# A change to a kernel

A Trainium2 kernel in Tile for eight cores. Each change is traced through the code before it is run; then its result is given, and at the end why.

## The inputs

From the reference program:

~~~python
kernel_name = 'mk_seq_postln_d1_jaxref_r4_20a0b9'
_drawn_inputs = setup_float32
def setup_float32(seed: int=0):
    np.random.seed(seed)
    _w = jnp.asarray
    def _L0_attn_setup():
        import jax, jax.numpy as jnp
        import numpy as np
        HIDDEN = 512
        KEY = 512
        EPS = 1e-05
        key = jax.random.key(0)
        k1, k2, k3 = jax.random.split(key, 3)
        B, S = (4, 512)
        x = jax.random.normal(k1, (B, S, HIDDEN), dtype=jnp.float32)
        bq = 1.0 / np.sqrt(HIDDEN)
        qkv = jax.random.uniform(k2, (HIDDEN, KEY * 3), minval=-bq, maxval=bq, dtype=jnp.float32)
        bo = 1.0 / np.sqrt(KEY)
        o_proj = jax.random.uniform(k3, (KEY, HIDDEN), minval=-bo, maxval=bo, dtype=jnp.float32)
        gamma = jnp.ones((HIDDEN,), dtype=jnp.float32)
        beta = jnp.zeros((HIDDEN,), dtype=jnp.float32)
        return {'x': x, 'qkv': qkv, 'o_proj': o_proj, 'gamma': gamma, 'beta': beta}
    _L0_attn_in = _L0_attn_setup()
    def _L0_ffn_setup():
        import jax, jax.numpy as jnp
        import numpy as np
        TOP_K = 2
        key = jax.random.key(0)
        ks = jax.random.split(key, 5)
        B, S, D, INTER, E = (4, 512, 512, 512, 8)
        x = jax.random.normal(ks[0], (B, S, D), dtype=jnp.float32)
        w1 = jax.random.normal(ks[1], (INTER, D), dtype=jnp.float32) * (1.0 / np.sqrt(D))
        w3 = jax.random.normal(ks[2], (INTER, INTER), dtype=jnp.float32) * (1.0 / np.sqrt(INTER))
        w2 = jax.random.normal(ks[3], (D, INTER), dtype=jnp.float32) * (1.0 / np.sqrt(INTER))
        wr = jax.random.normal(ks[4], (E, D), dtype=jnp.float32) * (1.0 / np.sqrt(D))
        return {'x': x, 'w1': w1, 'w3': w3, 'w2': w2, 'wr': wr}
    _L0_ffn_in = _L0_ffn_setup()
    _d = {'L0_attn_x': _L0_attn_in['x'], 'L0_attn_qkv': _L0_attn_in['qkv'], 'L0_attn_o_proj': _L0_attn_in['o_proj'], 'L0_attn_gamma': _L0_attn_in['gamma'], 'L0_attn_beta': _L0_attn_in['beta'], 'L0_ffn_w1': _L0_ffn_in['w1'], 'L0_ffn_w3': _L0_ffn_in['w3'], 'L0_ffn_w2': _L0_ffn_in['w2'], 'L0_ffn_wr': _L0_ffn_in['wr']}
    _x0 = _d['L0_attn_x']
    _d['L0_attn_x'] = jax.random.normal(jax.random.fold_in(jax.random.key(0), 1), (4, 2048, 512), dtype=_x0.dtype)
    del _x0
    return _d
def setup_float32(seed=0):
    import zlib
    import numpy as np
    out = dict(_drawn_inputs(seed))
    spreads = {'L0_attn_gamma': (1.0, 0.6), 'L0_attn_beta': (0.0, 0.504)}
    factors = {'L0_attn_qkv': 3.067, 'L0_attn_o_proj': 2.912, 'L0_ffn_w1': 8.0, 'L0_ffn_wr': 8.0}
    for name, (base, spread) in spreads.items():
        noise = np.random.default_rng([zlib.crc32(name.encode()), seed]).standard_normal(out[name].shape)
        drawn = base * np.exp(spread * noise) if base else spread * noise
        out[name] = jnp.asarray(drawn.astype(out[name].dtype))
    for name, factor in factors.items():
        out[name] = (out[name] * factor).astype(out[name].dtype)
    return out
def setup_inputs():
    return {k: jnp.asarray(v).astype(jnp.bfloat16) for k, v in setup_float32(0).items()}
~~~

## The kernel

This version passes the check below.

~~~python
import math
from contextlib import ExitStack
import numpy as np
import concourse.bass as bass
from concourse import masks, mybir
from concourse.libnrt import get_dma_mask_from_physical, logical_to_physical_core_id
F32 = mybir.dt.float32
BF16 = mybir.dt.bfloat16
ACT = mybir.ActivationFunctionType
ALU = mybir.AluOpType
AX = mybir.AxisListType
ENG = mybir.EngineType
P = 128
NS = 8
EPS = 1e-5
NEG = -1e30
CHIP = [list(range(8))]
def input_shard_spec():
    blk = ("hbm", ("core_a", "core_b"))
    return {
        "L0_attn_x": (("core_a", "core_b"), None, None),
        "L0_attn_o_proj": (None, "hbm"),
        "L0_ffn_w1": blk,
        "L0_ffn_w3": blk,
        "L0_ffn_w2": blk,
    }
def _mask_table():
    t = np.zeros((2, P, 2 * P), np.float32)
    s = np.arange(P)
    t[:, :, :P] = np.where(s[None, :] <= s[:, None], 0.0, NEG)
    t[0, :, P:] = NEG
    return t
def kernel(tc, ins, outs):
    nc = tc.nc
    out = outs[0]
    x = ins["L0_attn_x"]
    qkv, wo = ins["L0_attn_qkv"], ins["L0_attn_o_proj"]
    gam, bet = ins["L0_attn_gamma"], ins["L0_attn_beta"]
    w1, w3, w2, wr = (ins["L0_ffn_" + n] for n in ("w1", "w3", "w2", "wr"))
    isq = 1.0 / math.sqrt(512.0)
    table = nc.inline_tensor(_mask_table(), name="mask_table")
    par_sp = nc.sync.partition_id() % 2
    pid_pool = nc.gpsimd.partition_id()
    with ExitStack() as st:
        const = st.enter_context(tc.sbuf_pool(name="const", bufs=1))
        wk = st.enter_context(tc.sbuf_pool(name="wk", bufs=2))
        sm = st.enter_context(tc.sbuf_pool(name="sm", bufs=4))
        dr = st.enter_context(tc.tile_pool(name="dr", bufs=1, space=bass.MemoryType.DRAM))
        ps_s = st.enter_context(tc.psum_pool(name="ps_s", bufs=4))
        ps_t = st.enter_context(tc.psum_pool(name="ps_t", bufs=2))
        ps_m = st.enter_context(tc.psum_pool(name="ps_m", bufs=2))
        ident = const.tile([P, P], BF16, name="ident")
        masks.make_identity(nc, ident[:])
        nhalf = const.tile([P, 4], F32, name="nhalf")
        nc.gpsimd.memset(nhalf[:], -0.5)
        wqk = const.tile([P, 4, 1024], BF16, name="wqk")
        qv = qkv.rearrange("(b p) n -> p b n", p=P)
        xs = const.tile([P, 16, 512], BF16, name="xs")
        xr = x[0].rearrange("(j two q) f -> two q j f", two=2, q=P)
        xd = xs[:].rearrange("p (j two) f -> p two j f", two=2)
        def xload(w, j0, n):
            sel = par_sp if w == 0 else 1 - par_sp
            nc.sync.dma_start(xd[:, w, j0:j0 + n, :],
                              xr[bass.ds(sel, 1), :, j0:j0 + n, :].rearrange("o q j f -> q (o j) f"))
        nc.scalar.dma_start(wqk[:, :, 0:512], qv[:, :, 0:512])
        xload(0, 0, 2)
        xload(1, 0, 2)
        nc.scalar.dma_start(wqk[:, :, 512:1024], qv[:, :, 512:1024])
        g4 = const.tile([P, 4], BF16, name="g4")
        b4 = const.tile([P, 4], BF16, name="b4")
        nc.scalar.dma_start(g4[:], gam.rearrange("(b p) -> p b", p=P))
        nc.scalar.dma_start(b4[:], bet.rearrange("(b p) -> p b", p=P))
        xload(0, 2, 2)
        xload(1, 2, 2)
        wvn = const.tile([P, 512], BF16, name="wvn")
        nc.gpsimd.dma_start(wvn[:], qkv.rearrange("(b p) n -> b p n", p=P)[bass.ds(pid_pool // 2, 1), :, 1024:1536]
                            .rearrange("o p n -> p (o n)"))
        won = const.tile([P, 4, 256], BF16, name="won")
        nc.scalar.dma_start(won[:], wo.rearrange("(b p) n -> p b n", p=P))
        wn = const.tile([P, 3, 2, P], BF16, name="wn")
        for k, w in enumerate((w1, w3, w2)):
            nc.scalar.dma_start(wn[:, k], w.rearrange("(b p) n -> p b n", p=P))
        mask = const.tile([P, 2 * P], BF16, name="mask")
        nc.gpsimd.dma_start(mask[:], table[bass.ds(pid_pool % 2, 1)].rearrange("o p f -> p (o f)"))
        xload(0, 4, 2)
        xload(1, 4, 2)
        xload(0, 6, 2)
        xload(1, 6, 2)
        wrs = const.tile([8, 512], BF16, name="wrs")
        nc.scalar.dma_start(wrs[:], wr[:, :])
        iota8 = const.tile([P, 8], F32, name="iota8")
        nc.gpsimd.iota(iota8[:], [[1, 8]], base=0, channel_multiplier=0,
                       allow_small_or_imprecise_dtypes=True)
        frecv = const.tile([P, 8, 32], F32, name="frecv")
        nc.gpsimd.memset(frecv[:], 0.0)
        gf = const.tile([P, 4], F32, name="gf")
        gs = const.tile([P, 4], F32, name="gs")
        wqT = const.tile([P, 4, 512], BF16, name="wqT")
        wkT = const.tile([P, 4, 512], BF16, name="wkT")
        mm = const.tile([P, 4, 512], BF16, name="mm")
        dsb = const.tile([P, 4], BF16, name="dsb")
        csb = const.tile([P, 4], F32, name="csb")
        zs = const.tile([P, 16, 512], BF16, name="zs")
        zT = const.tile([P, 4, 2048], BF16, name="zT")
        yT = const.tile([P, 4, 1024], BF16, name="yT")
        wsh = const.tile([P, 4, 256], BF16, name="wsh")
        wall = const.tile([P, 8, 4, 256], BF16, name="wall")
        wvT = const.tile([P, 4, P], BF16, name="wvT")
        bbc = const.tile([P, 4, P], BF16, name="bbc")
        bo = const.tile([P, 512], F32, name="bo")
        xb = const.tile([P, NS, 512], F32, name="xb")
        x1 = const.tile([P, NS, 512], BF16, name="x1")
        x1T = const.tile([P, 4, NS * P], BF16, name="x1T")
        ot = const.tile([P, NS, 512], BF16, name="ot")
        wrT = const.tile([P, 4, 8], BF16, name="wrT")
        gate = const.tile([P, NS, 8], BF16, name="gate")
        lgs = const.tile([P, NS, 8], F32, name="lgs")
        h1 = const.tile([P, 4, NS * P], BF16, name="h1")
        fs = const.tile([P, 32], F32, name="fs")
        recv = dr.tile([NS, 7, P, 512], BF16, name="recv")
        def wfull(k, b):
            return wall[:, 2 * b:2 * b + 2, k, :]
        def wcols(k, b, c):
            return wall[:, 2 * b + c // 2, k, (c % 2) * P:(c % 2 + 1) * P]
        def transpose512(dst, src):
            for c2 in range(2):
                pt = ps_t.tile([P, 2, 4, P], BF16, name="pt")
                for ci in range(2):
                    for b in range(4):
                        c = 2 * c2 + ci
                        nc.tensor.transpose(pt[:, ci, b, :], src[:, b, c * P:(c + 1) * P], ident[:])
                nc.scalar.copy(dst[:, 2 * c2:2 * c2 + 2, :], pt[:].rearrange("p a b q -> p a (b q)"))
        def fold_qk():
            for i in range(4):
                pm = ps_m.tile([P, 512], F32, name="pm")
                for k in range(4):
                    nc.tensor.matmul(pm[:], lhsT=wqT[:, k, i * P:(i + 1) * P], rhs=wkT[:, k, :],
                                     start=k == 0, stop=k == 3)
                nc.scalar.activation(mm[:, i, :], pm[:], ACT.Identity, scale=gs[:, i:i + 1])
        def fold_c():
            pd = ps_s.tile([P, 4], F32, name="s")
            for k in range(4):
                for i in range(4):
                    nc.tensor.matmul(pd[:, k:k + 1], lhsT=wqk[:, i, k * P:(k + 1) * P], rhs=b4[:, i:i + 1],
                                     start=i == 0, stop=i == 3)
            nc.vector.tensor_scalar(dsb[:], pd[:], isq, None, ALU.mult)
            pc = ps_s.tile([P, 4], F32, name="s")
            for j in range(4):
                for k in range(4):
                    nc.tensor.matmul(pc[:, j:j + 1], lhsT=wkT[:, k, j * P:(j + 1) * P], rhs=dsb[:, k:k + 1],
                                     start=k == 0, stop=k == 3)
            nc.vector.tensor_tensor(csb[:], pc[:], gf[:], ALU.mult)
        def prep_blocks():
            pt = ps_t.tile([P, 4, P], BF16, name="pt")
            for v in range(4):
                nc.tensor.transpose(pt[:, v, :], wvn[:, v * P:(v + 1) * P], ident[:])
            nc.scalar.copy(wvT[:], pt[:])
            pt = ps_t.tile([P, 3, 2, P], BF16, name="pt")
            for k in range(3):
                for b in range(2):
                    nc.tensor.transpose(pt[:, k, b, :], wn[:, k, b, :], ident[:])
            nc.scalar.copy(wsh[:, 1:4, :], pt[:].rearrange("p k b q -> p k (b q)"))
            pw = ps_m.tile([P, 256], F32, name="pm")
            for v in range(4):
                nc.tensor.matmul(pw[:], lhsT=wvT[:, v, :], rhs=won[:, v, :], start=v == 0, stop=v == 3)
            nc.scalar.copy(wsh[:, 0, :], pw[:])
        mvs = {}
        def ln_stats(h):
            mv = sm.tile([P, 4, 2], F32, name="mv")
            rs = sm.tile([P, 4], F32, name="rs")
            for t in range(4):
                stt = sm.tile([P, 6], F32, name="stt")
                nc.vector.bn_stats(stt[:], xs[:, 4 * h + t, :])
                nc.vector.bn_aggr(mv[:, t, :], stt[:])
            nc.gpsimd.tensor_scalar(rs[:], mv[:, :, 1], EPS, None, ALU.add)
            nc.gpsimd.tensor_tensor(rs[:], rs[:], nhalf[:], ALU.pow)
            mvs[h] = (mv, rs)
        def ln_z(h):
            mv, rs = mvs[h]
            for t in range(4):
                nc.vector.tensor_scalar(zs[:, 4 * h + t, :], xs[:, 4 * h + t, :], mv[:, t, 0:1], rs[:, t:t + 1],
                                        ALU.subtract, ALU.mult)
        def z_transpose(j):
            pt = ps_t.tile([P, 4, 2, P], BF16, name="pt")
            for t in range(2):
                for b in range(4):
                    nc.tensor.transpose(pt[:, b, t, :], zs[:, 2 * j + t, b * P:(b + 1) * P], ident[:])
            nc.scalar.copy(zT[:, :, j * 256:(j + 1) * 256], pt[:].rearrange("p b t q -> p b (t q)"))
        def yproj(g):
            for jb in range(4):
                py = ps_m.tile([P, 256], F32, name="pm")
                for i in range(4):
                    rhs = zT[:, i, g * 512:(g + 1) * 512].rearrange("p (j w q) -> p j w q", w=2, q=P)[:, :, 0, :]
                    nc.tensor.matmul(py[:], lhsT=mm[:, i, jb * P:(jb + 1) * P], rhs=rhs, start=i == 0, stop=i == 3)
                nc.scalar.activation(yT[:, jb, g * 256:(g + 1) * 256], py[:], ACT.Identity,
                                     scale=gf[:, jb:jb + 1], bias=csb[:, jb:jb + 1])
        S = {}
        def scores(j):
            nk = (2 * j + 2) * P
            nch = (nk + 511) // 512
            mx = sm.tile([P, 4], F32, name="mx")
            ss = []
            for c in range(nch):
                lo, hi = c * 512, min(nk, c * 512 + 512)
                s = ps_s.tile([P, 512], F32, name="s")
                last = c == nch - 1
                for b in range(4):
                    nc.tensor.matmul(s[:, 0:hi - lo], lhsT=yT[:, b, j * P:(j + 1) * P], rhs=zT[:, b, lo:hi],
                                     start=b == 0, stop=b == 3 and not last)
                if last:
                    nc.tensor.matmul(s[:, hi - lo - 256:hi - lo], lhsT=ident[:], rhs=mask[:],
                                     start=False, stop=True)
                nc.vector.reduce_max(mx[:, c:c + 1], s[:, 0:hi - lo], axis=AX.X)
                ss.append((s, lo, hi))
            S[j] = dict(ss=ss, mx=mx, nch=nch)
        def expo(j):
            d = S[j]
            nch = d["nch"]
            nm = sm.tile([P, 1], F32, name="nm")
            nc.vector.tensor_reduce(nm[:], d["mx"][:, 0:nch], axis=AX.X, op=ALU.max, negate=True)
            pr = wk.tile([P, 2048], BF16, name="pr")
            l4 = sm.tile([P, 4], F32, name="l4")
            for c, (s, lo, hi) in enumerate(d["ss"]):
                nc.scalar.activation(pr[:, lo:hi], s[:, 0:hi - lo], ACT.Exp, bias=nm[:], scale=1.0,
                                     accum_out=l4[:, c:c + 1])
            d.update(pr=pr, l4=l4)
        def ptrans(j):
            d = S[j]
            prT = wk.tile([P, 16, P], BF16, name="prT")
            nt = 2 * j + 2
            for t0 in range(0, nt, 8):
                n = min(8, nt - t0)
                pt = ps_t.tile([P, 8, P], BF16, name="pt")
                for t in range(n):
                    nc.tensor.transpose(pt[:, t, :], d["pr"][:, (t0 + t) * P:(t0 + t + 1) * P], ident[:])
                if t0 == 0:
                    nc.vector.tensor_copy(prT[:, t0:t0 + n, :], pt[:, 0:n, :])
                else:
                    nc.scalar.copy(prT[:, t0:t0 + n, :], pt[:, 0:n, :])
            d["prT"] = prT
        def av(j):
            d = S[j]
            nt = 2 * j + 2
            po = ps_m.tile([P, 4, P], F32, name="pm")
            for b in range(4):
                for t in range(nt):
                    nc.tensor.matmul(po[:, b, :], lhsT=zs[:, t, b * P:(b + 1) * P], rhs=d["prT"][:, t, :],
                                     start=t == 0, stop=t == nt - 1)
            ls = sm.tile([P, 1], F32, name="ls")
            nc.vector.reduce_sum(ls[:], d["l4"][:, 0:d["nch"]], axis=AX.X)
            ri = sm.tile([P, 1], F32, name="ri")
            nc.vector.reciprocal(ri[:], ls[:])
            oT = wk.tile([P, 4, P], BF16, name="oT")
            nc.vector.tensor_tensor(oT[:], po[:], gf[:].unsqueeze(2).to_broadcast([P, 4, P]), ALU.mult)
            d.update(oT=oT, ri=ri)
        def wvo(j):
            d = S[j]
            pu = ps_m.tile([P, 512], F32, name="pm")
            for b in range(4):
                nc.tensor.matmul(pu[:], lhsT=d["oT"][:, b, :], rhs=wfull(0, b), start=b == 0, stop=b == 3)
            u = wk.tile([P, 512], F32, name="u")
            nc.vector.scalar_tensor_tensor(u[:], pu[:], d["ri"][:], xb[:, j, :], ALU.mult, ALU.add)
            stt = sm.tile([P, 6], F32, name="stt")
            mv = sm.tile([P, 2], F32, name="mv2")
            nc.vector.bn_stats(stt[:], u[:])
            nc.vector.bn_aggr(mv[:], stt[:])
            rr = sm.tile([P, 2], F32, name="rr")
            nc.gpsimd.tensor_scalar(rr[:, 0:1], mv[:, 1:2], EPS, None, ALU.add)
            nc.gpsimd.tensor_scalar(rr[:, 1:2], mv[:, 1:2], 1.0 + EPS, EPS * EPS, ALU.mult, ALU.add)
            nc.gpsimd.tensor_tensor(rr[:], rr[:], nhalf[:, 0:2], ALU.pow)
            d.update(u=u, mv=mv, rr=rr)
        def norm(j):
            d = S[j]
            mv, rr, u = d["mv"], d["rr"], d["u"]
            nc.vector.tensor_scalar(x1[:, j, :], u[:], mv[:, 0:1], rr[:, 0:1], ALU.subtract, ALU.mult)
            nb = sm.tile([P, 1], F32, name="nb")
            nc.vector.tensor_scalar(nb[:], mv[:, 0:1], rr[:, 1:2], -1.0, ALU.mult, ALU.mult)
            nc.scalar.activation(ot[:, j, :], u[:], ACT.Identity, scale=rr[:, 1:2], bias=nb[:])
        def x1_transpose(j):
            pt = ps_t.tile([P, 4, P], BF16, name="pt")
            for b in range(4):
                nc.tensor.transpose(pt[:, b, :], x1[:, j, b * P:(b + 1) * P], ident[:])
            nc.vector.tensor_copy(x1T[:, :, j * P:(j + 1) * P], pt[:])
        def logits(j):
            pl = ps_m.tile([P, 8], F32, name="pm")
            for b in range(4):
                nc.tensor.matmul(pl[:], lhsT=x1T[:, b, j * P:(j + 1) * P], rhs=wrT[:, b, :],
                                 start=b == 0, stop=b == 3)
            nc.vector.tensor_copy(lgs[:, j, :], pl[:])
        def gates(g):
            js = slice(4 * g, 4 * g + 4)
            m8 = sm.tile([P, 4, 8], F32, name="m8")
            i8 = sm.tile([P, 4, 8], mybir.dt.uint32, name="i8")
            for t in range(4):
                nc.vector.max(m8[:, t, :], lgs[:, 4 * g + t, :])
                nc.vector.max_index(i8[:, t, :], m8[:, t, :], lgs[:, 4 * g + t, :])
            idf = sm.tile([P, 4, 2], F32, name="idf")
            nc.vector.tensor_copy(idf[:], i8[:, :, 0:2])
            df = sm.tile([P, 4], F32, name="df")
            nc.vector.tensor_tensor(df[:], m8[:, :, 0], m8[:, :, 1], ALU.subtract)
            th = sm.tile([P, 4], F32, name="th")
            nc.scalar.activation(th[:], df[:], ACT.Tanh, scale=0.5)
            gg = sm.tile([P, 4, 2], F32, name="gg")
            nc.vector.tensor_scalar(gg[:, :, 0], th[:], 0.5, 0.5, ALU.mult, ALU.add)
            nc.vector.tensor_scalar(gg[:, :, 1], th[:], -0.5, 0.5, ALU.mult, ALU.add)
            oh = sm.tile([P, 2, 4, 8], F32, name="oh")
            for k in range(2):
                nc.vector.tensor_tensor(oh[:, k], iota8[:].unsqueeze(1).to_broadcast([P, 4, 8]),
                                        idf[:, :, k:k + 1].to_broadcast([P, 4, 8]), ALU.is_equal)
                nc.vector.tensor_tensor(oh[:, k], oh[:, k], gg[:, :, k:k + 1].to_broadcast([P, 4, 8]), ALU.mult)
            nc.vector.tensor_tensor(gate[:, js, :], oh[:, 0], oh[:, 1], ALU.add)
        def ffn1(g):
            for ib in range(4):
                ph = ps_s.tile([P, 512], F32, name="s")
                for b in range(4):
                    nc.tensor.matmul(ph[:], lhsT=wcols(1, b, ib), rhs=x1T[:, b, g * 512:(g + 1) * 512],
                                     start=b == 0, stop=b == 3)
                nc.scalar.activation(h1[:, ib, g * 512:(g + 1) * 512], ph[:], ACT.Silu)
        def ffn2(j):
            ph = ps_s.tile([P, 512], F32, name="s")
            for b in range(4):
                nc.tensor.matmul(ph[:], lhsT=h1[:, b, j * P:(j + 1) * P], rhs=wfull(2, b),
                                 start=b == 0, stop=b == 3)
            h2 = wk.tile([P, 512], BF16, name="h2")
            nc.scalar.activation(h2[:], ph[:], ACT.Silu)
            S[j]["h2"] = h2
        facc = []
        def facc_add(j):
            if not facc:
                facc.append(ps_m.tile([P, 4, 8], F32, name="pm"))
            for b in range(4):
                nc.tensor.matmul(facc[0][:, b, :], lhsT=S[j]["h2"][:, b * P:(b + 1) * P], rhs=gate[:, j, :],
                                 start=j == 0 and b == 0, stop=j == NS - 1 and b == 3, skip_group_check=True)
        outr = out.rearrange("b (j two q) f -> b two j q f", two=2, q=P)
        def send(cc, arm, dst_ap, src_ap, sem):
            dst = logical_to_physical_core_id(arm.logical - arm.logical % 8)
            cc.remote_dma(dst_ap, src_ap, remote_sem=sem, pid=dst % 8, routing_id=arm.pa.rid,
                          dma_engine_mask=get_dma_mask_from_physical(arm.pa.phys, dst))
        def arrivals(arm):
            return sum(get_dma_mask_from_physical(logical_to_physical_core_id(arm.logical + r),
                                                  arm.pa.phys).bit_count() for r in range(1, 8))
        def gather(cc, j):
            for arm in tc.SwitchCoreId([ENG.Pool], n=128):
                me = arm.logical % 8
                if me:
                    if j < NS:
                        send(cc, arm, recv[j, me - 1], ot[:, j, :], cc.sems[j])
                    else:
                        send(cc, arm, frecv[:, me, :], fs[:], cc.sems[NS])
                    continue
                if j == 0:
                    cc.wait_entry_barrier(synchronizes=[recv[:], frecv[:]])
                    nc.gpsimd.dma_start(outr[0, 0, 0, 8:P], ot[8:P, 0, :])
                elif j < NS:
                    nc.gpsimd.dma_start(outr[0, 0, j], ot[:, j, :])
                if j > 0:
                    cc.wait_inc(cc.sems[j - 1], arrivals(arm), acquire=[recv[j - 1]])
                    nc.gpsimd.dma_start(outr[0, 1, j - 1], recv[j - 1, 0])
                    nc.gpsimd.dma_start(outr[1:4, :, j - 1], recv[j - 1, 1:7].rearrange("(b t) q f -> b t q f", t=2))
                if j == NS:
                    cc.wait_inc(cc.sems[NS], arrivals(arm), acquire=[frecv[:]])
        ordered = {ENG.PE, ENG.Activation, ENG.DVE}
        with tc.manual_schedule(engines=ordered):
            nc.scalar.activation(gs[:, 0:1], nhalf[:, 0:1], ACT.Exp)
            ln_stats(0)
            nc.vector.tensor_copy(gf[:], g4[:])
            nc.vector.tensor_scalar(gs[:], g4[:], isq, None, ALU.mult)
            transpose512(wqT, wqk[:, :, 0:512])
            transpose512(wkT, wqk[:, :, 512:1024])
            fold_qk()
            ln_z(0)
            ln_stats(1)
            fold_c()
            prep_blocks()
            with tc.collective(replica_groups=CHIP, shared_outs=[wall[:]], sems=1) as cc:
                inc = cc.remote_dma_broadcast_einops(
                    wall[:].rearrange("p r k c -> p r (k c)"), wsh[:].rearrange("p k c -> p (k c)"),
                    remote_sem=cc.sems[0], repeat="R p f -> S p R f")
                cc.wait_inc(cc.sems[0], inc, acquire=[wall[:]])
            z_transpose(0)
            z_transpose(1)
            yproj(0)
            ln_z(1)
            scores(0)
            z_transpose(2)
            z_transpose(3)
            yproj(1)
            expo(0)
            ptr = ps_m.tile([P, 4, 8], BF16, name="pm")
            for b in range(4):
                nc.tensor.transpose(ptr[:, b, :], wrs[:, b * P:(b + 1) * P], ident[0:8, 0:8])
            nc.vector.tensor_copy(wrT[:], ptr[:])
            nc.vector.tensor_copy(bbc[:], b4[:].unsqueeze(2).to_broadcast([P, 4, P]))
            with tc.collective(replica_groups=CHIP, shared_outs=[recv[:], frecv[:]], sems=NS + 1) as cc:
                for j in range(1, NS + 3):
                    if j < NS:
                        scores(j)
                    if 0 <= j - 1 < NS:
                        ptrans(j - 1)
                    if j < NS:
                        expo(j)
                    if j == 1:
                        ln_stats(2)
                        ln_z(2)
                        z_transpose(4)
                        z_transpose(5)
                        yproj(2)
                    if j == 2:
                        ln_stats(3)
                        ln_z(3)
                        z_transpose(6)
                        z_transpose(7)
                        yproj(3)
                        pb = ps_m.tile([P, 512], F32, name="pm")
                        for b in range(4):
                            nc.tensor.matmul(pb[:], lhsT=bbc[:, b, :], rhs=wfull(0, b), start=b == 0, stop=b == 3)
                        nc.vector.tensor_copy(bo[:], pb[:])
                        for s in range(NS):
                            nc.gpsimd.tensor_scalar(xb[:, s, :], xs[:, 2 * s, :], 2.0, None, ALU.mult)
                            nc.gpsimd.tensor_tensor(xb[:, s, :], xb[:, s, :], bo[:], ALU.add)
                    if 0 <= j - 2 < NS:
                        wvo(j - 2)
                    if 0 <= j - 3 < NS:
                        x1_transpose(j - 3)
                        logits(j - 3)
                    if 0 <= j - 1 < NS:
                        av(j - 1)
                    if j == NS:
                        ffn1(0)
                        gates(0)
                    if j == NS + 1:
                        for t in range(4):
                            ffn2(t)
                    if 0 <= j - 2 < NS:
                        norm(j - 2)
                    if 0 <= j - 3 < NS:
                        gather(cc, j - 3)
                x1_transpose(NS - 1)
                logits(NS - 1)
                for t in range(4):
                    facc_add(t)
                gates(1)
                ffn1(1)
                for t in range(4, NS):
                    ffn2(t)
                    if t > 4:
                        facc_add(t - 1)
                facc_add(NS - 1)
                nc.vector.tensor_copy(fs[:], facc[0][:].rearrange("p b e -> p (b e)"))
                gather(cc, NS)
            nc.vector.tensor_copy(frecv[:, 0, :], fs[:])
            fsf = const.tile([P, 32], F32, name="fsf")
            fsum = const.tile([P, 32], BF16, name="fsum")
            nc.vector.tensor_reduce(fsf[:], frecv[:].rearrange("p r c -> p c r"), axis=AX.X, op=ALU.add)
            nc.vector.tensor_copy(fsum[:], fsf[:])
            pf = ps_s.tile([8, 512], F32, name="s")
            for b in range(4):
                nc.tensor.matmul(pf[:], lhsT=fsum[:, b * 8:(b + 1) * 8], rhs=wfull(3, b), start=b == 0, stop=b == 3)
            fin = const.tile([8, 512], F32, name="fin")
            nc.vector.tensor_tensor(fin[:], pf[:], x1[0:8, 0, :], ALU.add)
            st8 = const.tile([8, 6], F32, name="st8")
            mv8 = const.tile([8, 2], F32, name="mv8")
            r8 = const.tile([8, 1], F32, name="r8")
            nc.vector.bn_stats(st8[:], fin[:])
            nc.vector.bn_aggr(mv8[:], st8[:])
            nc.gpsimd.tensor_scalar(r8[:], mv8[:, 1:2], EPS, None, ALU.add)
            nc.gpsimd.tensor_tensor(r8[:], r8[:], nhalf[0:8, 0:1], ALU.pow)
            fo = const.tile([8, 512], BF16, name="fo")
            nc.vector.tensor_scalar(fo[:], fin[:], mv8[:, 0:1], r8[:], ALU.subtract, ALU.mult)
            nc.sync.dma_start(out[0, 0:8, :], fo[:])
~~~

## The check

Each version is built for the chip and then run in the instruction-level simulator with its race detector on. The run must end, and the outputs must be finite and agree with the reference within bounds. A version can fail by a data race, a semaphore race, a deadlock, NaN or inf, wrong values, a read of memory that it has not written, or a refusal by the build. The simulator fills memory that was never written with NaN and refuses most reads of bytes that still belong to an earlier tile. Tile gives a tile its slot at its first write; tiles of one tag take their slots in the order in which the code first writes them, while other ready work may be reordered; a deadlock over slots is found when the kernel is built. The race detector takes semaphore waits and drains, with what follows from them, as order. Queue order serves between TensorE's matmuls and transposes, except in the row-tile case below; on another engine it does not order a compute instruction's write after an earlier compute instruction's read, whatever the distance. It also counts as data races, when nothing orders them, two engines on one PSUM bank and 32-partition quadrant, reads included; two matmuls from different row tiles of one tiling mode into one bank and quadrant; and two Pool instructions in which different Q7 cores both read or both write the same 16 partitions, the cores being counted from each operand's start partition. A wait on an engine's compute instruction covers its earlier compute instructions. Most reads of SBUF or PSUM bytes last written under another tensor's name are refused, padding included.

## Change 1, to the kernel above

~~~diff
--- before.py
+++ after.py
@@ -63,31 +63,33 @@
             nc.sync.dma_start(xd[:, w, j0:j0 + n, :],
                               xr[bass.ds(sel, 1), :, j0:j0 + n, :].rearrange("o q j f -> q (o j) f"))
         nc.scalar.dma_start(wqk[:, :, 0:512], qv[:, :, 0:512])
-        xload(0, 0, 2)
-        xload(1, 0, 2)
-        nc.scalar.dma_start(wqk[:, :, 512:1024], qv[:, :, 512:1024])
         g4 = const.tile([P, 4], BF16, name="g4")
         b4 = const.tile([P, 4], BF16, name="b4")
+        xload(0, 0, 1)
+        xload(1, 0, 1)
+        nc.sync.dma_start(wqk[:, :, 512:1024], qv[:, :, 512:1024])
         nc.scalar.dma_start(g4[:], gam.rearrange("(b p) -> p b", p=P))
         nc.scalar.dma_start(b4[:], bet.rearrange("(b p) -> p b", p=P))
+        xload(0, 1, 1)
+        xload(1, 1, 1)
         xload(0, 2, 2)
         xload(1, 2, 2)
         wvn = const.tile([P, 512], BF16, name="wvn")
         nc.gpsimd.dma_start(wvn[:], qkv.rearrange("(b p) n -> b p n", p=P)[bass.ds(pid_pool // 2, 1), :, 1024:1536]
                             .rearrange("o p n -> p (o n)"))
+        mask = const.tile([P, 2 * P], BF16, name="mask")
+        nc.gpsimd.dma_start(mask[:], table[bass.ds(pid_pool % 2, 1)].rearrange("o p f -> p (o f)"))
         won = const.tile([P, 4, 256], BF16, name="won")
-        nc.scalar.dma_start(won[:], wo.rearrange("(b p) n -> p b n", p=P))
+        nc.sync.dma_start(won[:], wo.rearrange("(b p) n -> p b n", p=P))
         wn = const.tile([P, 3, 2, P], BF16, name="wn")
         for k, w in enumerate((w1, w3, w2)):
-            nc.scalar.dma_start(wn[:, k], w.rearrange("(b p) n -> p b n", p=P))
-        mask = const.tile([P, 2 * P], BF16, name="mask")
-        nc.gpsimd.dma_start(mask[:], table[bass.ds(pid_pool % 2, 1)].rearrange("o p f -> p (o f)"))
+            nc.sync.dma_start(wn[:, k], w.rearrange("(b p) n -> p b n", p=P))
         xload(0, 4, 2)
         xload(1, 4, 2)
         xload(0, 6, 2)
         xload(1, 6, 2)
         wrs = const.tile([8, 512], BF16, name="wrs")
-        nc.scalar.dma_start(wrs[:], wr[:, :])
+        nc.sync.dma_start(wrs[:], wr[:, :])
         iota8 = const.tile([P, 8], F32, name="iota8")
         nc.gpsimd.iota(iota8[:], [[1, 8]], base=0, channel_multiplier=0,
                        allow_small_or_imprecise_dtypes=True)
@@ -129,7 +131,11 @@
                     for b in range(4):
                         c = 2 * c2 + ci
                         nc.tensor.transpose(pt[:, ci, b, :], src[:, b, c * P:(c + 1) * P], ident[:])
-                nc.scalar.copy(dst[:, 2 * c2:2 * c2 + 2, :], pt[:].rearrange("p a b q -> p a (b q)"))
+                view = pt[:].rearrange("p a b q -> p a (b q)")
+                if c2 == 0:
+                    nc.scalar.copy(dst[:, 0:2, :], view)
+                else:
+                    nc.vector.tensor_copy(dst[:, 2:4, :], view)
         def fold_qk():
             for i in range(4):
                 pm = ps_m.tile([P, 512], F32, name="pm")
@@ -137,13 +143,14 @@
                     nc.tensor.matmul(pm[:], lhsT=wqT[:, k, i * P:(i + 1) * P], rhs=wkT[:, k, :],
                                      start=k == 0, stop=k == 3)
                 nc.scalar.activation(mm[:, i, :], pm[:], ACT.Identity, scale=gs[:, i:i + 1])
-        def fold_c():
+        def fold_d():
             pd = ps_s.tile([P, 4], F32, name="s")
             for k in range(4):
                 for i in range(4):
                     nc.tensor.matmul(pd[:, k:k + 1], lhsT=wqk[:, i, k * P:(k + 1) * P], rhs=b4[:, i:i + 1],
                                      start=i == 0, stop=i == 3)
             nc.vector.tensor_scalar(dsb[:], pd[:], isq, None, ALU.mult)
+        def fold_c():
             pc = ps_s.tile([P, 4], F32, name="s")
             for j in range(4):
                 for k in range(4):
@@ -165,34 +172,36 @@
                 nc.tensor.matmul(pw[:], lhsT=wvT[:, v, :], rhs=won[:, v, :], start=v == 0, stop=v == 3)
             nc.scalar.copy(wsh[:, 0, :], pw[:])
         mvs = {}
-        def ln_stats(h):
-            mv = sm.tile([P, 4, 2], F32, name="mv")
-            rs = sm.tile([P, 4], F32, name="rs")
-            for t in range(4):
+        def ln_stats(g):
+            mv = sm.tile([P, 2, 2], F32, name="mv")
+            rs = sm.tile([P, 2], F32, name="rs")
+            for t in range(2):
                 stt = sm.tile([P, 6], F32, name="stt")
-                nc.vector.bn_stats(stt[:], xs[:, 4 * h + t, :])
+                nc.vector.bn_stats(stt[:], xs[:, 2 * g + t, :])
                 nc.vector.bn_aggr(mv[:, t, :], stt[:])
             nc.gpsimd.tensor_scalar(rs[:], mv[:, :, 1], EPS, None, ALU.add)
-            nc.gpsimd.tensor_tensor(rs[:], rs[:], nhalf[:], ALU.pow)
-            mvs[h] = (mv, rs)
-        def ln_z(h):
-            mv, rs = mvs[h]
-            for t in range(4):
-                nc.vector.tensor_scalar(zs[:, 4 * h + t, :], xs[:, 4 * h + t, :], mv[:, t, 0:1], rs[:, t:t + 1],
+            nc.gpsimd.tensor_tensor(rs[:], rs[:], nhalf[:, 0:2], ALU.pow)
+            mvs[g] = (mv, rs)
+        def ln_z(g):
+            mv, rs = mvs[g]
+            for t in range(2):
+                nc.vector.tensor_scalar(zs[:, 2 * g + t, :], xs[:, 2 * g + t, :], mv[:, t, 0:1], rs[:, t:t + 1],
                                         ALU.subtract, ALU.mult)
+        def residual(j):
+            nc.vector.scalar_tensor_tensor(xb[:, j, :], xs[:, 2 * j, :], 2.0, bo[:], ALU.mult, ALU.add)
         def z_transpose(j):
             pt = ps_t.tile([P, 4, 2, P], BF16, name="pt")
             for t in range(2):
                 for b in range(4):
                     nc.tensor.transpose(pt[:, b, t, :], zs[:, 2 * j + t, b * P:(b + 1) * P], ident[:])
             nc.scalar.copy(zT[:, :, j * 256:(j + 1) * 256], pt[:].rearrange("p b t q -> p b (t q)"))
-        def yproj(g):
+        def yproj(j0, n):
             for jb in range(4):
-                py = ps_m.tile([P, 256], F32, name="pm")
+                py = ps_m.tile([P, n * P], F32, name="pm")
                 for i in range(4):
-                    rhs = zT[:, i, g * 512:(g + 1) * 512].rearrange("p (j w q) -> p j w q", w=2, q=P)[:, :, 0, :]
+                    rhs = zT[:, i, j0 * 256:(j0 + n) * 256].rearrange("p (j w q) -> p j w q", w=2, q=P)[:, :, 0, :]
                     nc.tensor.matmul(py[:], lhsT=mm[:, i, jb * P:(jb + 1) * P], rhs=rhs, start=i == 0, stop=i == 3)
-                nc.scalar.activation(yT[:, jb, g * 256:(g + 1) * 256], py[:], ACT.Identity,
+                nc.scalar.activation(yT[:, jb, j0 * P:(j0 + n) * P], py[:], ACT.Identity,
                                      scale=gf[:, jb:jb + 1], bias=csb[:, jb:jb + 1])
         S = {}
         def scores(j):
@@ -359,88 +368,150 @@
                     nc.gpsimd.dma_start(outr[1:4, :, j - 1], recv[j - 1, 1:7].rearrange("(b t) q f -> b t q f", t=2))
                 if j == NS:
                     cc.wait_inc(cc.sems[NS], arrivals(arm), acquire=[frecv[:]])
-        ordered = {ENG.PE, ENG.Activation, ENG.DVE}
+        ordered = {ENG.PE, ENG.Activation, ENG.DVE, ENG.Pool}
         with tc.manual_schedule(engines=ordered):
             nc.scalar.activation(gs[:, 0:1], nhalf[:, 0:1], ACT.Exp)
+            transpose512(wqT, wqk[:, :, 0:512])
             ln_stats(0)
             nc.vector.tensor_copy(gf[:], g4[:])
             nc.vector.tensor_scalar(gs[:], g4[:], isq, None, ALU.mult)
-            transpose512(wqT, wqk[:, :, 0:512])
+            fold_d()
             transpose512(wkT, wqk[:, :, 512:1024])
+            ln_stats(1)
+            ln_z(0)
             fold_qk()
-            ln_z(0)
-            ln_stats(1)
             fold_c()
+            ln_stats(2)
+            ln_z(1)
+            z_transpose(0)
+            yproj(0, 1)
+            z_transpose(1)
+            yproj(1, 1)
+            ln_stats(3)
+            ln_z(2)
             prep_blocks()
             with tc.collective(replica_groups=CHIP, shared_outs=[wall[:]], sems=1) as cc:
                 inc = cc.remote_dma_broadcast_einops(
                     wall[:].rearrange("p r k c -> p r (k c)"), wsh[:].rearrange("p k c -> p (k c)"),
                     remote_sem=cc.sems[0], repeat="R p f -> S p R f")
                 cc.wait_inc(cc.sems[0], inc, acquire=[wall[:]])
-            z_transpose(0)
-            z_transpose(1)
-            yproj(0)
-            ln_z(1)
             scores(0)
+            ln_z(3)
             z_transpose(2)
+            expo(0)
+            scores(1)
             z_transpose(3)
-            yproj(1)
-            expo(0)
+            yproj(2, 2)
+            ptrans(0)
+            expo(1)
+            ln_stats(4)
+            scores(2)
+            av(0)
+            ptrans(1)
+            expo(2)
+            ln_z(4)
+            ln_stats(5)
+            scores(3)
+            av(1)
+            z_transpose(4)
+            ptrans(2)
+            expo(3)
+            ln_z(5)
+            ln_stats(6)
+            z_transpose(5)
+            yproj(4, 2)
+            av(2)
+            ln_z(6)
+            ln_stats(7)
             ptr = ps_m.tile([P, 4, 8], BF16, name="pm")
             for b in range(4):
                 nc.tensor.transpose(ptr[:, b, :], wrs[:, b * P:(b + 1) * P], ident[0:8, 0:8])
             nc.vector.tensor_copy(wrT[:], ptr[:])
             nc.vector.tensor_copy(bbc[:], b4[:].unsqueeze(2).to_broadcast([P, 4, P]))
+            scores(4)
+            ptrans(3)
+            expo(4)
+            ln_z(7)
+            z_transpose(6)
+            z_transpose(7)
+            yproj(6, 2)
+            pb = ps_m.tile([P, 512], F32, name="pm")
+            for b in range(4):
+                nc.tensor.matmul(pb[:], lhsT=bbc[:, b, :], rhs=wfull(0, b), start=b == 0, stop=b == 3)
+            nc.vector.tensor_copy(bo[:], pb[:])
+            residual(0)
+            wvo(0)
+            residual(1)
+            residual(2)
+            av(3)
+            residual(3)
             with tc.collective(replica_groups=CHIP, shared_outs=[recv[:], frecv[:]], sems=NS + 1) as cc:
-                for j in range(1, NS + 3):
-                    if j < NS:
-                        scores(j)
-                    if 0 <= j - 1 < NS:
-                        ptrans(j - 1)
-                    if j < NS:
-                        expo(j)
-                    if j == 1:
-                        ln_stats(2)
-                        ln_z(2)
-                        z_transpose(4)
-                        z_transpose(5)
-                        yproj(2)
-                    if j == 2:
-                        ln_stats(3)
-                        ln_z(3)
-                        z_transpose(6)
-                        z_transpose(7)
-                        yproj(3)
-                        pb = ps_m.tile([P, 512], F32, name="pm")
-                        for b in range(4):
-                            nc.tensor.matmul(pb[:], lhsT=bbc[:, b, :], rhs=wfull(0, b), start=b == 0, stop=b == 3)
-                        nc.vector.tensor_copy(bo[:], pb[:])
-                        for s in range(NS):
-                            nc.gpsimd.tensor_scalar(xb[:, s, :], xs[:, 2 * s, :], 2.0, None, ALU.mult)
-                            nc.gpsimd.tensor_tensor(xb[:, s, :], xb[:, s, :], bo[:], ALU.add)
-                    if 0 <= j - 2 < NS:
-                        wvo(j - 2)
-                    if 0 <= j - 3 < NS:
-                        x1_transpose(j - 3)
-                        logits(j - 3)
-                    if 0 <= j - 1 < NS:
-                        av(j - 1)
-                    if j == NS:
-                        ffn1(0)
-                        gates(0)
-                    if j == NS + 1:
-                        for t in range(4):
-                            ffn2(t)
-                    if 0 <= j - 2 < NS:
-                        norm(j - 2)
-                    if 0 <= j - 3 < NS:
-                        gather(cc, j - 3)
-                x1_transpose(NS - 1)
-                logits(NS - 1)
+                scores(5)
+                wvo(1)
+                ptrans(4)
+                expo(5)
+                norm(0)
+                wvo(2)
+                av(4)
+                norm(1)
+                gather(cc, 0)
+                residual(4)
+                x1_transpose(0)
+                scores(6)
+                wvo(3)
+                ptrans(5)
+                expo(6)
+                norm(2)
+                x1_transpose(1)
+                wvo(4)
+                gather(cc, 1)
+                av(5)
+                norm(3)
+                residual(5)
+                x1_transpose(2)
+                gather(cc, 2)
+                scores(7)
+                ptrans(6)
+                wvo(5)
+                expo(7)
+                norm(4)
+                x1_transpose(3)
+                residual(6)
                 for t in range(4):
-                    facc_add(t)
+                    logits(t)
+                av(6)
+                norm(5)
+                gather(cc, 3)
+                residual(7)
+                ffn1(0)
+                ptrans(7)
+                wvo(6)
+                x1_transpose(4)
+                gates(0)
+                av(7)
+                norm(6)
+                x1_transpose(5)
+                gather(cc, 4)
+                ffn2(0)
+                ffn2(1)
+                wvo(7)
+                facc_add(0)
+                facc_add(1)
+                ffn2(2)
+                x1_transpose(6)
+                gather(cc, 5)
+                ffn2(3)
+                norm(7)
+                facc_add(2)
+                for t in range(4, 7):
+                    logits(t)
+                facc_add(3)
+                x1_transpose(7)
+                logits(7)
+                ffn1(1)
+                gather(cc, 6)
                 gates(1)
-                ffn1(1)
+                gather(cc, 7)
                 for t in range(4, NS):
                     ffn2(t)
                     if t > 4:
~~~

### Trace

1. Hunks in order.
 - Loads: `wqk` second half, `won`, `wn`, `wrs` move to the sync queue; `xload(0,0,2)` splits into single blocks; `mask` load moves up on Pool.
 - `transpose512`: the second half's evacuation goes to VectorE; tag `pt`.
 - `fold_c` splits into `fold_d` (writes `dsb`) and `fold_c` (reads it); tag `s`.
 - `ln_stats`/`ln_z` work on two blocks instead of four; tags `mv`, `rs`, `stt`.
 - New `residual(j)` writes `xb[:, j]` on VectorE; it was Pool work.
 - `yproj(j0, n)`: `py` becomes `[P, n*P]`, tag `pm`.
 - `ordered` gains Pool; the whole issue order is rewritten. Touched by order: `pr`, `prT`, `oT`, `u`, `h2` (pool `wk`, `bufs=2`), tags `s` (4), `pt` (2), `pm` (2), the `sm` tags (4).

2. Loads. `xload(0,0,1)` and `xload(1,0,1)` fill `xd[:, w, 0:1]`; `(.,1,1)` fills `1:2`; then 2, 4 and 6 with two each: j = 0..7 for both w, so `xs` is covered in full. `wqk` keeps both halves. A plain copy may be issued from SP. All DMA destinations are still written before their first reader in the code.

3. `transpose512`. The VectorE copy reads a bf16 PSUM tile and writes `dst[:, 2:4, :]` in SBUF; the PSUM page allows VectorE reads of any dtype. Shapes `[P, 2, 512]` agree on both sides.

4. Fold. Is `dsb` written before `fold_c`? `fold_d()` comes just before `transpose512(wkT, ...)`, and `fold_c()` after `fold_qk()`. `fold_d` needs `wqk` in full and `b4`, both loaded. `gf` and `gs` are written ahead of `fold_qk` and `fold_c`. `csb` is ready before `yproj(0, 1)`.

5. Statistics. g runs 0..7; `ln_stats(0)` covers blocks 0 and 1, `ln_stats(7)` 14 and 15. `nhalf[:, 0:2]` matches `rs` `[P, 2]`. Order: stats 0, 1, z 0, stats 2, z 1, stats 3, z 2, z 3, then stats 4, z 4, stats 5, z 5, and so on. At most two `mv` are live against four slots.

6. `yproj`. `yproj(0,1)` reads `zT[..., 0:256]` after `z_transpose(0)` and writes `yT[..., 0:128]`. `yproj(2,2)` reads 512:1024 after `z_transpose(3)`; `yproj(6,2)` reads 1536:2048 after `z_transpose(7)`. Each `scores(j)` follows the projection of j: `scores(4)` follows `yproj(4, 2)`, `scores(6)` follows `yproj(6, 2)`.

7. `residual`. `bo` is copied from `pb` before `residual(0)`, and `residual(0)` precedes `wvo(0)`. Later: `residual(4)` before `wvo(4)`, 5 before `wvo(5)`, 6 before `wvo(6)`, 7 before `wvo(7)`. The operands are all SBUF with one fp32 immediate. No row of `xb` is read unwritten.

8. Slots of `pr` and `prT`. `expo(j)` writes `pr`, `ptrans(j)` reads it. Order: expo 0, ptrans 0, expo 1, ptrans 1, expo 2, ptrans 2, and to the end alike. `prT`: ptrans 0, av 0, ptrans 1, av 1, ptrans 2, av 2, ptrans 3, av 3. Two slots are enough for both.

9. Slots of `s`. Chunks per j are 1, 1, 2, 2, 3, 3, 4, 4. `expo(j)` always precedes `scores(j+1)`: `expo(5)` before `scores(6)`, whose four chunks then take four freed slots. No excess here.

10. Slots of `oT`. `av(j)` writes it in `nc.vector.tensor_tensor(oT[:], po[:], ...)`, and the last reader is the matmul `lhsT=d["oT"][:, b, :]` in `wvo(j)`. The pool is `wk` with `bufs=2`, unchanged. New order: `av(0)`, `av(1)`, `av(2)`, ..., `residual(0)`, `wvo(0)`. Is there a `wvo` between `av(1)` and `av(2)`? The lines between are `z_transpose(4)`, `ptrans(2)`, `expo(3)`, `ln_z(5)`, `ln_stats(6)`, `z_transpose(5)`, `yproj(4, 2)`: none. So `oT(0)` and `oT(1)` hold both slots when `av(2)` makes its first write to the third. That VectorE write must wait for the four matmuls of `wvo(0)`.

11. Can TensorE get to `wvo(0)` while VectorE stands at the `oT` write of `av(2)`? VectorE and TensorE are both in `ordered`, so each keeps the order of the code. TensorE's path after the `po` matmuls of `av(2)`: the `ptr` transposes, `scores(4)`, `ptrans(3)`, `z_transpose(6)`, `z_transpose(7)`, `yproj(6, 2)`, `pb`, then `wvo(0)`. `z_transpose(6)` reads `zs[:, 12:14]`, written by `ln_z(6)`, which is VectorE work placed directly after `av(2)`. `ln_z(6)` therefore stands behind the blocked `oT` write. The cycle is: `oT(2)` write waits for `wvo(0)`; `wvo(0)` stands behind `z_transpose(6)` on TensorE; that waits for `ln_z(6)`; that stands behind the `oT(2)` write on VectorE.

12. Second path to the same stop: `po(2)` keeps one `pm` slot, since the blocked instruction reads it, and `ptr` takes the other, to be freed only by `nc.vector.tensor_copy(wrT[:], ptr[:])`, also behind it. `yproj(6, 2)` then has no `pm` slot, and it too precedes `wvo(0)`. No reordering is open, because the engines concerned are under `manual_schedule`.

13. Earlier order, as a comparison: the loop ran `wvo(j - 2)` ahead of `av(j - 1)`, so at most one `oT` was live. The new order has three.

14. Remaining tags. `u`: wvo 0, wvo 1, norm 0, wvo 2, norm 1, wvo 3, norm 2, wvo 4, norm 3: two live. `h2`: ffn2 0, 1, facc 0, 1, ffn2 2, 3, facc 2, 3: two live. `ri` and `l4` have four slots and at most three live. `facc` holds one `pm` slot from `facc_add(0)` on; the later `pl` tiles pass through the other and are read at once. Those close.

15. Pool order. `wait_inc` for `wall` now stands ahead of `ln_stats(4)` on Pool; every core's send depends on `prep_blocks`, which needs no later Pool work. Core 0's waits in `gather` rest on sends by other cores, which do not wait for core 0 beyond the entry barriers and its earlier broadcast into `wall`. The builder's inner lines for the collective are not printed.

16. Weighing. Operands, coverage and writers before readers look sound. The `oT` cycle does not depend on timing: three tiles of a two-slot tag are demanded before the first is read by a matmul that itself depends on later VectorE work. It is met while the kernel is built, when slots are assigned, ahead of any simulation. Forecast: a deadlock over the slots of `oT`.

Verdict before the run: it deadlocks (chance of passing: 3 in 100).

### Result

The version deadlocked.

~~~text
concourse.bass_interp.DeadlockException: Deadlock detected!
Tile oT_706 (needed by I-707, InstTensorTensor from kernel.py::263) is waiting for a slot of tag 'oT' (without tag= or offset=, a tile's tag is its name) of pool 'wk' (bufs=2); all of that tag's slots are held by oT_542, oT_604.
If the tiles on a line above must be live at the same time, raise bufs= for their tag or give some of them another tag.
Core 0, ins I-708, InstTensorScalarPtr from kernel.py::188 deadlocked waiting for instruction I-707, InstTensorTensor from kernel.py::263 to start in instruction I-708
Core 0, ins I-709, InstTensorScalarPtr from kernel.py::188 deadlocked waiting for instruction I-708, InstTensorScalarPtr from kernel.py::188 to start in instruction I-709
Core 0, ins I-713, InstBNStats from kernel.py::180 deadlocked waiting for instruction I-709, InstTensorScalarPtr from kernel.py::188 to start in instruction I-713
Core 0, ins I-714, InstBNStatsAggregate from kernel.py::181 deadlocked waiting for instruction I-713, InstBNStats from kernel.py::180 to complete in instruction I-714
Core 0, ins I-716, InstBNStats from kernel.py::180 deadlocked waiting for instruction I-714, InstBNStatsAggregate from kernel.py::181 to start in instruction I-716
Core 0, ins I-716, InstBNStats from kernel.py::180 deadlocked waiting for instruction I-713, InstBNStats from kernel.py::180 to start in instruction I-716
Core 0, ins I-717, InstBNStatsAggregate from kernel.py::181 deadlocked waiting for instruction I-716, InstBNStats from kernel.py::180 to complete in instruction I-717
Core 0, ins I-718, InstTensorScalarPtr from kernel.py::182 deadlocked waiting for instruction I-717, InstBNStatsAggregate from kernel.py::181 to complete in instruction I-718
Core 0, ins I-718, InstTensorScalarPtr from kernel.py::182 deadlocked waiting for instruction I-714, InstBNStatsAggregate from kernel.py::181 to complete in instruction I-718
Core 0, ins I-719, InstTensorTensor from kernels/tile_own_03c28a47ea
~~~

## Trying a fix

Step 10 found it: the message's oT_706, written by I-707 in `av(2)`, lacks a slot because oT_542 and oT_604 of `av(0)` and `av(1)` hold both of `wk`. Moving `oT` to `sm`, with four slots, supplies the required third and keeps the new order.

~~~diff
--- before.py
+++ after.py
@@ -260,5 +260,5 @@
             ri = sm.tile([P, 1], F32, name="ri")
             nc.vector.reciprocal(ri[:], ls[:])
-            oT = wk.tile([P, 4, P], BF16, name="oT")
+            oT = sm.tile([P, 4, P], BF16, name="oT")
             nc.vector.tensor_tensor(oT[:], po[:], gf[:].unsqueeze(2).to_broadcast([P, 4, P]), ALU.mult)
             d.update(oT=oT, ri=ri)
~~~

At most three `oT` tiles are live: 0 to 2 before `wvo(0)`, then 1 to 3 after `av(3)`; four slots cover them. They add 2 KiB per partition to roughly 187 KiB, under 208. Recounted in code order, no other tag exceeds its slots, `u` and `h2` reaching exactly two. The remaining risk is the ordered Pool queue around the collectives, which the deadlock kept from being exercised. Chance of passing: 87 in 100.

The patched version passed the check.

The pass confirms that four `sm` slots let the new order run, and the feared Pool order raised no complaint; it was not run on a chip. The patch cures the fault for the check: every line of the change stays, no order is added, and the price is 2 KiB per partition. Raising `wk` to `bufs=3` would also supply the third slot, but would enlarge `pr`, `prT`, `u` and `h2` too.

## Why change 1 failed

The deciding rule is the check's slot rule: a tile takes its slot at its first write, and a deadlock over slots is found when the kernel is built. Before the change the loop ran `wvo(j - 2)` ahead of `av(j - 1)`. Each `oT` was therefore read before the next was written, and two slots were enough.

On a chip. The build stops while the instructions are being ordered, so no program exists and nothing reaches a chip.

The trace in hindsight. The forecast was right, and steps 10 and 11 decided it. The printed chain supports the VectorE half of the cycle; the TensorE half follows from the code.

Step 15 is false in "`wait_inc` for `wall` now stands ahead of `ln_stats(4)` on Pool": that call only declares a coming count and by default holds no engine; later accesses to `wall` on this core wait. Step 15 also leaned on unprinted collective lines. Step 4 is false in "`fold_d` needs `wqk` in full": its matmuls read `wqk[:, i, k * P:(k + 1) * P]` for k up to 3, which is only the columns 0 to 511. None of this affects the verdict.

Step 12's second path, through the `pm` slots, starts from the same blocked write. The patched version lets that write proceed, so the path is gone there.

To carry over. When hand-ordered work on several engines is re-interleaved, count, for each tile of a pool tag, the tiles of its tag that are live together until its last reader: that tile and the later ones written and still to be read. If the count exceeds `bufs`, check whether that reader stands behind work that follows the blocked write.
